# A change to a kernel

A Trainium2 kernel in raw Bass. Each change is traced through the code before it is run; then its result is given, and at the end why.

## The inputs

From the reference program:

~~~python
kernel_name = 'mk_gnn_resnorm_d4_gnn_r64_1dfcb5'
~~~

The reference program's inputs, by name, type and shape:

~~~text
x: float32 [100000, 64]
src: int32 [50000]
dst: int32 [50000]
edge_type_200: int32 [50000]
edge_weight: float32 [50000]
L0_gnn_relation_embed: float32 [200, 64]
L0_gnn_W_h: float32 [64, 256]
L0_gnn_W_t: float32 [64, 256]
L0_gnn_W_r: float32 [64, 256]
L0_gnn_att_h: float32 [4, 64]
L0_gnn_att_t: float32 [4, 64]
L0_gnn_att_r: float32 [4, 64]
L0_gnn_W_o: float32 [256, 64]
L1_gnn_W: float32 [64, 64]
L1_gnn_b: float32 [64]
L1_gnn_gamma: float32 [64]
L1_gnn_beta: float32 [64]
L2_gnn_W: float32 [3, 64, 64]
L2_gnn_bias: float32 [64]
L3_gnn_W_lin: float32 [64, 64]
L3_gnn_b_lin: float32 [64]
L3_gnn_eps: float32 [1]
L3_gnn_W1: float32 [64, 64]
L3_gnn_gamma: float32 [64]
L3_gnn_beta: float32 [64]
L3_gnn_W2: float32 [64, 64]
~~~

## The kernel

This version passes the check below. Parts that the changes do not touch are left out, as marked.

~~~python
from contextlib import ExitStack, contextmanager
import concourse.bass as bass
from concourse import mybir
P = 128
N = 100000
E = 50000
D = 64
H = 4
R = 200
BLK = 256
NBLK = 392
NP = BLK * NBLK
J = NP // P
TILES = 392
EP = TILES * P
# ... lines 16 to 75 left out
def recycle(nc):
    nc.clear_and_free_semaphores(SPENT)
    SPENT.clear()
    nc.all_engine_barrier()
# ... lines 80 to 83 left out
    def sb(name, shape, dt=F32):
        return ctx.enter_context(nc.sbuf_tensor(name, shape, dt))
# ... lines 86 to 99 left out
    t.turned = sb("turned", [Q, 3, 4, BLK])
# ... lines 101 to 126 left out
def histogram(nc, t, lo, hi):
    with ExitStack() as ctx:
        def sb(name, shape, dt=F32):
            return ctx.enter_context(nc.sbuf_tensor(name, shape, dt))
# ... lines 131 to 185 left out
        def _(pe_):
# ... lines 187 to 210 left out
            for k, source in enumerate((node[:, 0], cnt[:, 1], node[:, 1])):
                for g in range(4):
                    pe_.wait_ge(chain, 26 if k == 0 else 26 + 4 * (k - 1) + g + 1)
                    for m in range(2):
                        ins = nc.tensor.transpose(ps[0:Q, 4 + g, m * P:(m + 1) * P],
                                                  source[:, m, g * Q:(g + 1) * Q], t.ident[:])
# ... lines 217 to 231 left out
def make_keys(nc, t, key, w, lo, hi, y, flip, arrays):
    with ExitStack() as ctx:
        def sb(name, shape, dt=F32):
            return ctx.enter_context(nc.sbuf_tensor(f"mk_{name}", shape, dt))
# ... lines 236 to 249 left out
        def _(sp):
            for n, a in enumerate(arrays[0:3]):
# ... lines 252 to 284 left out
def order_keys(nc, t, key, w, y, z, flip, raw):
    with ExitStack() as ctx:
        def sb(name, shape, dt=F32):
            return ctx.enter_context(nc.sbuf_tensor(f"ok_{name}", shape, dt))
# ... lines 289 to 295 left out
        chain, turned, back = sem("chain"), sem("turned"), sem("back")
# ... lines 297 to 313 left out
        def _(dve):
# ... lines 315 to 317 left out
            def exchange(split, d, source=None):
                a, b = split(side(c.n) if source is None else source[:], d)
                if source is not None:
# ... lines 321 to 369 left out
        def _(sp):
# ... lines 371 to 376 left out
            for o in range(2):
                rows = t.ordered[o, 0:EP].rearrange("(p j) -> p j", p=P)
                after = t.ordered[o, TILES:TILES + EP].rearrange("(p j) -> p j", p=P)
                sp.dma_start(raw[:, o, 1:TILES + 1], rows).then_inc(loaded, 16)
                sp.dma_start(raw[:, o, TILES + 1:TILES + 2], after[:, 0:1], allow_slow_non_contiguous=True).then_inc(loaded, 16)
                sp.dma_start(raw[1:P, o, 0:1], rows[0:P - 1, TILES - 1:TILES], allow_slow_non_contiguous=True).then_inc(loaded, 16)
            sp.wait_ge(loaded, 96)
def read_keys(nc, t, raw):
    with ExitStack() as ctx:
# ... lines 386 to 388 left out
        chain = ctx.enter_context(semaphore(nc, "rk_chain"))
# ... lines 390 to 414 left out
        def sb(name, shape, dt=F32):
            return ctx2.enter_context(nc.sbuf_tensor(name, shape, dt))
# ... lines 417 to 429 left out
    def sb(name, shape, dt=F32):
        return ctx.enter_context(nc.sbuf_tensor(name, shape, dt))
# ... lines 432 to 464 left out
def segment_scan(nc, t, name, factor, adds, outs, reverse, biggest=False):
    C = len(adds)
# ... lines 467 to 471 left out
    with ExitStack() as ctx:
        ends = ctx.enter_context(nc.sbuf_tensor(f"{name}_ends", [P, 2, C], F32))
        across = ctx.enter_context(nc.sbuf_tensor(f"{name}_across", [C, 4, P], F32))
        into = ctx.enter_context(nc.sbuf_tensor(f"{name}_into", [P, C], F32))
        whole = ctx.enter_context(nc.sbuf_tensor(f"{name}_whole", [P, 1], F32))
        ps = ctx.enter_context(nc.psum_tensor(f"{name}_ps", [P, 3, 512], F32))
        chain = ctx.enter_context(semaphore(nc, f"{name}_chain"))
        turned = ctx.enter_context(semaphore(nc, f"{name}_turned"))
        block = ctx.enter_context(nc.Block())
        @block.vector
        def _(dve):
# ... lines 483 to 498 left out
            c.link(nc.vector.tensor_copy(into[:], ps[:, 2, 0:C]))
            for k in range(C):
                c.link(nc.vector.tensor_tensor_scan(way(outs[k]), way(factor), way(adds[k]), into[:, k:k + 1],
# ... lines 502 to 509 left out
def to_tiles(nc, t, name, rows, outs):
    F = len(rows)
    with ExitStack() as ctx:
# ... lines 513 to 515 left out
        turned = ctx.enter_context(semaphore(nc, f"{name}_turned"))
# ... lines 517 to 536 left out
def edge_fields(nc, t):
    with ExitStack() as ctx:
        def sb(name, shape, dt=F32):
            return ctx.enter_context(nc.sbuf_tensor(name, shape, dt))
# ... lines 541 to 554 left out
        with ExitStack() as c2:
            ps = c2.enter_context(nc.psum_tensor("field_ps", [P, 3, 512], F32))
            chain = c2.enter_context(semaphore(nc, "field_chain"))
# ... lines 558 to 560 left out
            turned = c2.enter_context(semaphore(nc, "firsts_turned"))
# ... lines 562 to 584 left out
            def _(dve):
# ... lines 586 to 591 left out
                for k, runs in enumerate((t.runs_s, t.runs_t)):
                    nc.vector.tensor_tensor(runs[:, 1:TILES], keys[:, k, 2:TILES + 1], keys[:, k, 1:TILES], ALU.is_equal)
                    c.link(nc.vector.memset(runs[:, 0:1], 0.0))
                for k, (last, put) in enumerate(((t.last_s, t.put_s), (last_t, t.put_t))):
# ... lines 596 to 612 left out
                for k, (span, node) in enumerate(((t.span_s, t.fix_node_s), (t.span_t, t.fix_node_t))):
                    first, after = keys[:, k, 1:2], keys[:, k, TILES + 1:TILES + 2]
# ... lines 615 to 623 left out
                    c.link(nc.vector.tensor_tensor(a, first, after, ALU.is_equal))
# ... lines 625 to 635 left out
    with ExitStack() as ctx:
        tmp = ctx.enter_context(nc.sbuf_tensor("dinv_tmp", [P, 2, TILES], F32))
        chain = ctx.enter_context(semaphore(nc, "dinv_chain"))
        root = ctx.enter_context(semaphore(nc, "dinv_root"))
# ... lines 640 to 664 left out
def weights(nc, ctx, t, w):
    def sb(name, shape, dt=F32):
        return ctx.enter_context(nc.sbuf_tensor(name, shape, dt))
# ... lines 668 to 686 left out
    with ExitStack() as c2:
# ... lines 688 to 705 left out
        def part(table, m):
            return table.rearrange("(p j) w -> p j w", p=P)[:, m * (J // XC):(m + 1) * (J // XC), :]
# ... lines 708 to 716 left out
        for h in (0, 1):
            half = slice(h * D, (h + 1) * D)
            loads.append((wo4[half], w["L0_gnn_W_o"].rearrange("(h k) d -> k h d", h=H)))
            for n, a in enumerate((w["L1_gnn_W"], w["L2_gnn_W"][0], w["L2_gnn_W"][2], w["L3_gnn_W1_T"], w["L3_gnn_W2_T"])):
                loads.append((stack[half, n, :], a))
            for n, a in enumerate((w["L1_gnn_b"], w["L2_gnn_bias"], w["L3_gnn_b_lin"])):
                loads.append((brow[0:1, n, half], a))
            for n, a in enumerate((w["L3_gnn_gamma"], w["L3_gnn_beta"])):
                loads.append((t.gb3[half, n:n + 1], a.rearrange("o d -> d o")))
            for n, a in enumerate((w["L0_gnn_att_h"], w["L0_gnn_att_t"], w["L0_gnn_att_r"])):
# ... lines 727 to 823 left out
def edge_scores(nc, t, x):
    with ExitStack() as ctx:
        def sb(name, shape, dt=F32):
            return ctx.enter_context(nc.sbuf_tensor("sc_" + name, shape, dt))
# ... lines 828 to 843 left out
        gathered, turned, xt_ready = sems("gathered"), sems("turned"), sems("xt_ready")
# ... lines 845 to 886 left out
        def _(act):
            @skewed(act, PAIRS, 1)
            def _(ago):
                for i, u in ago(1):
                    for q in range(4):
# ... lines 892 to 894 left out
                        for b, (lo, hi) in enumerate(parts):
# ... lines 896 to 899 left out
                    for b, (lo, hi) in enumerate(parts):
# ... lines 901 to 903 left out
        def _(dve):
# ... lines 905 to 908 left out
            def _(ago):
                for i, u in ago(0):
# ... lines 911 to 913 left out
                    for b, (lo, hi) in enumerate(parts):
# ... lines 915 to 927 left out
        def _(pe):
            @skewed(pe, PAIRS, 1)
            def _(ago):
# ... lines 931 to 937 left out
                for i, u in ago(1):
                    pe.wait_ge(xt_ready[u], i + 1)
                    def project(q):
# ... lines 941 to 943 left out
                        for b, (lo, hi) in enumerate(parts):
# ... lines 945 to 947 left out
                    def score(q):
# ... lines 949 to 952 left out
                        for b, (lo, hi) in enumerate(parts):
# ... lines 954 to 965 left out
                    for b, (lo, hi) in enumerate(parts):
# ... lines 967 to 970 left out
def edge_softmax(nc, t):
    with ExitStack() as ctx:
        def sb(name, shape, dt=F32):
            return ctx.enter_context(nc.sbuf_tensor("sm_" + name, shape, dt))
# ... lines 975 to 1012 left out
        with ExitStack() as c2:
            chain = c2.enter_context(semaphore(nc, "sm_chain"))
# ... lines 1015 to 1021 left out
def edge_pass(nc, t, name, kind, runs, span, fix, table=None, idx=None, put=None, target=None):
    heads = kind in ("heads", "heads_out")
    W = H * D if heads else D
    G = table.shape[1] if table is not None else 0
    O = target.shape[1]
    turned = kind in ("heads_out", "cheb2")
    C = {"heads_out": 2, "cheb2": 1}.get(kind, 0)
# ... lines 1029 to 1033 left out
    banks = kind == "heads" and table is not None
    with ExitStack() as ctx:
        def sb(n, shape, dt=F32):
            return ctx.enter_context(nc.sbuf_tensor(f"{name}_{n}", shape, dt))
# ... lines 1038 to 1051 left out
        if table is not None:
            got = sb("got", [P, RING, CT, G])
        if heads and table is not None:
# ... lines 1055 to 1092 left out
        def _(pool):
            def gather(n):
# ... lines 1095 to 1103 left out
                for c in range(CT):
                    at = bass.IndirectOffsetOnAxis(idx[:, n * CT + c:n * CT + c + 1], 0)
                    if heads:
                        pool.indirect_dma_start(out=got[:, u, c, :], out_offset=None, in_=table, in_offset=at,
                                                bounds_check=EP - 1, oob_is_err=False).then_inc(gathered[u], 16)
                    else:
                        pool.indirect_dma_start(out=got[:, u, c, :], out_offset=None, in_=table, in_offset=at
# ... lines 1111 to 1118 left out
            if table is None:
                payload_rows(nc, t, t.raw, 1, range(UNDER_HOP), t.got_t)
            if table is not None:
# ... lines 1122 to 1151 left out
        def _(dve):
# ... lines 1153 to 1156 left out
            if heads and table is not None:
# ... lines 1158 to 1161 left out
            def _(ago):
                for i, u in ago(0):
                    at = bass.ds(order(i, u) * CT, CT)
                    if table is not None:
# ... lines 1166 to 1168 left out
                    if heads:
# ... lines 1170 to 1172 left out
                        if table is None:
# ... lines 1174 to 1208 left out
                    if kind == "gin":
                        dve.wait_ge(gt_done, order(i, u) + 1)
                        wait(dve, lin_done, order(i, u) - 1)
                        for b, (lo, hi) in enumerate(parts):
# ... lines 1213 to 1252 left out
        def _(act):
            if kind == "gin":
                act.dma_start(lin[D:D + 1, :], t.b_lin).then_inc(setup, 16)
            if heads and table is not None:
# ... lines 1257 to 1260 left out
            def _(i):
                for u in range(RING):
# ... lines 1263 to 1270 left out
                    if heads and table is not None:
# ... lines 1272 to 1282 left out
                    if turned:
                        act.wait_ge(rt_done, order(i, u) + 1)
                        past(act, product, i, u, 1)
                        for m in range(C):
                            for b, (lo, hi) in enumerate(parts):
# ... lines 1288 to 1332 left out
def attention(nc, t):
    recycle(nc)
    tables = (t.edges_a, t.edges_b)
    edge_pass(nc, t, "hop0", "heads", t.runs_s, t.span_s, t.fix_edge, target=tables[0])
    for k in range(1, 4):
        recycle(nc)
        a, b = tables[(k - 1) % 2], tables[k % 2]
        edge_pass(nc, t, f"hop{k}", "heads", t.runs_s, t.span_s, t.fix_edge, table=a, idx=t.next_col, target=b)
    recycle(nc)
    edge_pass(nc, t, "hop4", "heads_out", t.runs_s, t.span_s, t.fix_node_s, table=tables[1], idx=t.next_col, put=t.put_s, target=t.sum0)
T = 14
# ... lines 1344 to 1346 left out
def chunk(table, i, u, width=D):
    return table[0:NP, :].rearrange("(p j) w -> p j w", p=P)[:, bass.ds((i * 2 + u) * T, T), 0:width]
# ... lines 1349 to 1352 left out
def dense_pass(nc, t, name, kind, src, add, weight, outs, bias=None, x1=None):
    gathered_in = kind in ("round", "join")
    with ExitStack() as ctx:
        def sb(n, shape, dt=F32):
            return ctx.enter_context(nc.sbuf_tensor(f"{name}_{n}", shape, dt))
# ... lines 1358 to 1370 left out
        if bias is not None:
            biases = 2 if kind == "join" else 1
# ... lines 1373 to 1375 left out
        banks = 1 if kind == "join" else 2
# ... lines 1377 to 1379 left out
        turned, gt_ready, product = sems("turned"), sems("gt_ready"), sems("product")
# ... lines 1381 to 1384 left out
        if kind == "join":
# ... lines 1386 to 1400 left out
        deep = {"first": 5, "cheb": 5, "round": 7, "join": 9}[kind]
        @block.sync
        def _(sp):
            @skewed(sp, STEPS, deep)
            def _(ago):
# ... lines 1406 to 1414 left out
                if kind == "join":
# ... lines 1416 to 1440 left out
        def _(pool):
# ... lines 1442 to 1446 left out
            @skewed(pool, STEPS, SHIFT if kind != "join" else JOIN + 1)
            def _(ago):
# ... lines 1449 to 1456 left out
                if gathered_in:
                    for i, u in ago(SHIFT):
                        pool.wait_ge(scaled[u], i + 1)
                        nc.gpsimd.tensor_tensor(v[:, u], v[:, u], per_feature((beta if kind == "join" else t.beta1)[:]),
# ... lines 1461 to 1467 left out
        def _(dve):
            if bias is not None:
                c = Chain(dve, bias_chain)
                if kind == "join":
# ... lines 1472 to 1475 left out
                    blocks += [(grow[:, q], t.rows[0:1, bias, q], t.gamma1[0:1], gmean[0:1, 2 + n:3 + n])
                               for n, (_, q) in enumerate(halves)]
# ... lines 1478 to 1501 left out
            @skewed(dve, STEPS, {"first": SHIFT, "cheb": NORM, "round": SHIFT, "join": JOIN}[kind])
            def _(ago):
# ... lines 1504 to 1508 left out
                if kind == "join":
# ... lines 1510 to 1528 left out
                for i, u in ago(NORM):
# ... lines 1530 to 1536 left out
                    if kind == "join":
# ... lines 1538 to 1568 left out
                if kind == "join":
# ... lines 1570 to 1581 left out
        def _(pe):
            if bias is not None:
                ins = nc.tensor.matmul(ps_t[0:3, 0, 0:P], t.ones[0:1, 0:3], t.rows[0:1, bias, :], start=True, stop=True)
                if kind == "join":
# ... lines 1586 to 1590 left out
            def _(ago):
                for i, u in ago(TURN):
# ... lines 1593 to 1596 left out
                    if kind == "join":
# ... lines 1598 to 1604 left out
                for i, u in ago(PROD):
# ... lines 1606 to 1615 left out
                    if kind == "join":
# ... lines 1617 to 1620 left out
                    if kind == "join":
# ... lines 1622 to 1624 left out
        def _(act):
            @skewed(act, STEPS, JOIN if kind == "join" else NORM)
            def _(ago):
# ... lines 1628 to 1630 left out
                if kind == "join":
# ... lines 1632 to 1634 left out
                for i, u in ago(TURN):
                    act.wait_ge(turned[u], i + 1)
                    wait(act, (g_product if kind == "join" else product)[u], i)
# ... lines 1638 to 1647 left out
                if kind == "join":
# ... lines 1649 to 1652 left out
def node_degrees(nc, t):
    with ExitStack() as c2:
# ... lines 1655 to 1657 left out
        chain = c2.enter_context(semaphore(nc, "deg_chain"))
        root = c2.enter_context(semaphore(nc, "deg_root"))
# ... lines 1660 to 1688 left out
        def sb(n, shape, dt=F32):
            return ctx.enter_context(nc.sbuf_tensor(f"bn_{n}", shape, dt))
# ... lines 1691 to 1700 left out
        loaded, g_ready, turned, gt_ready, product = sems("loaded"), sems("g_ready"), sems("turned"), sems("gt_ready"), sems("product")
# ... lines 1702 to 1779 left out
        def sb(n, shape, dt=F32):
            return ctx.enter_context(nc.sbuf_tensor(f"last_{n}", shape, dt))
# ... lines 1782 to 1873 left out
CHUNKS = TILES // T
OWN = D + 3
def round_tensors(nc, ctx, t):
    def sb(name, shape, dt=F32):
        return ctx.enter_context(nc.sbuf_tensor(name, shape, dt))
# ... lines 1879 to 1884 left out
    shared = sb("payload_or_bias_rows", [P, CHUNKS, P])
# ... lines 1886 to 1899 left out
    t.own1 = dram("own1", [NP, D + 2])
    t.xt1 = dram("xt1", [NP, D + 2])
    t.state = [None] + [dram(f"state{k}", [NP + EP + P, D]) for k in (1, 2, 3)]
# ... lines 1903 to 1905 left out
def round_weights(nc, t, w):
    with ExitStack() as ctx:
        def sb(n, shape, dt=F32):
            return ctx.enter_context(nc.sbuf_tensor("rw_" + n, shape, dt))
# ... lines 1910 to 1913 left out
        rows = sb("rows", [1, 8, D])
        split, rest = sb("split", [3, 3, D], BF16), sb("rest", [3, 3, D])
        ps = ctx.enter_context(nc.psum_tensor("rw_ps", [P, 2, 512], F32))
        blank, padded, loaded, chain, turned, spread, kept, placed = (sem(n) for n in (
            "blank", "padded", "loaded", "chain", "turned", "spread", "kept", "placed"))
        block = ctx.enter_context(nc.Block())
        @block.sync
        def _(sp):
            sp.wait_ge(blank, 1)
            for k in (1, 2, 3):
                sp.dma_start(t.state[k][NP + EP:NP + EP + P, :], t.tail[:, 0:D]).then_inc(padded, 16)
            sp.dma_start(t.x2[NP:NP + P, :], t.tail[:]).then_inc(padded, 16)
            for h in range(2):
                half = slice(h * D, (h + 1) * D)
                sp.dma_start(cols[half, 0:1], w["L1_gnn_gamma"].rearrange("o d -> d o"), allow_slow_non_contiguous=True).then_inc(loaded, 16)
                sp.dma_start(cols[half, 1:2], w["L1_gnn_beta"].rearrange("o d -> d o"), allow_slow_non_contiguous=True).then_inc(loaded, 16)
            sp.wait_ge(chain, 26)
            sp.dma_start(t.bias_scratch.rearrange("(o r) d -> o r d", o=1), rows[:, 0:6, :]).then_inc(kept, 16)
            sp.wait_ge(kept, 16)
            for k in range(3):
                for n in range(T):
                    sp.dma_start(t.bt[2 * n:2 * n + 2, k, n * D:(n + 1) * D], t.bias_scratch[2 * k:2 * k + 2, :]).then_inc(placed, 16)
            sp.wait_ge(placed, 16 * 3 * T)
            sp.wait_ge(padded, 64)
        @block.tensor
        def _(pe):
            pe.wait_ge(loaded, 64)
            nc.tensor.matmul(ps[0:1, 0, 0:D], cols[0:D, 1:2], t.dense1[0:D, 0:D], start=True, stop=True).then_inc(turned, 1)
            pe.wait_ge(chain, 26)
            for k, row in enumerate((1, 6, 7)):
                ins = nc.tensor.matmul(ps[0:3, 1, k * D:(k + 1) * D], t.ones[0:1, 0:3], rows[:, row, :], start=True, stop=True)
            ins.then_inc(spread, 1)
        @block.vector
        def _(dve):
            nc.vector.memset(t.tail[:], 0.0).then_inc(blank, 1)
            nc.vector.memset(t.bt[:], 0.0)
            nc.vector.memset(t.gw[:], 0.0)
            nc.vector.memset(t.ones3[:], 1.0)
            c = Chain(dve, chain)
            c.link(nc.vector.memset(rows[:], 0.0))
            dve.wait_ge(loaded, 64)
            c.link(nc.vector.tensor_scalar(t.dense1g[:], t.dense1[:], cols[:, 0:1], None, ALU.mult))
            dve.wait_ge(turned, 1)
            c.link(nc.vector.tensor_copy(rows[:, 2, :], ps[0:1, 0, 0:D]))
            c.link(nc.vector.tensor_copy(rows[:, 1, :], t.rows[0:1, 0, 0:D]))
            c.link(nc.vector.tensor_copy(rows[:, 3, :], t.rows[0:1, 0, 0:D]))
            c.link(nc.vector.tensor_tensor(rows[:, 6, :], rows[:, 2, :], rows[:, 3, :], ALU.add))
            halves = [(slice(h * D, (h + 1) * D), slice(h * D, (h + 1) * D)) for h in range(2)]
            made = [(t.gw[p, q], t.dense1g[p, q], t.gamma1[p], mean[p, 0:1]) for p, q in halves]
            made += [(rows[:, 4 + n, :], rows[:, 2 + n, :], t.gamma1[0:1], mean[0:1, 1 + n:2 + n]) for n in range(2)]
            for out, given, gamma, m in made:
                c.link(nc.vector.tensor_tensor(out, given, gamma, ALU.mult))
                c.link(nc.vector.tensor_reduce(m, out, AX.X, ALU.add))
                c.link(nc.vector.tensor_scalar(m, m, 1.0 / D, None, ALU.mult))
                c.link(nc.vector.tensor_scalar(out, out, m, None, ALU.subtract))
            c.link(nc.vector.tensor_tensor(rows[:, 7, :], rows[:, 4, :], rows[:, 5, :], ALU.add))
            c.link(nc.vector.tensor_reduce(mean[:, 4:5], t.beta1[:], AX.X, ALU.add))
            c.link(nc.vector.tensor_scalar(mean[:, 4:5], mean[:, 4:5], 1.0 / D, None, ALU.mult))
            c.link(nc.vector.tensor_scalar(t.beta_c[:], t.beta1[:], mean[:, 4:5], None, ALU.subtract))
            dve.wait_ge(spread, 1)
            for m in range(3):
                c.link(nc.vector.tensor_copy(rest[:, 0, :], ps[0:3, 1, m * D:(m + 1) * D]))
                for k in range(3):
                    c.link(nc.vector.tensor_copy(split[:, k, :], rest[:, k, :]))
                    if k < 2:
                        c.link(nc.vector.tensor_tensor(rest[:, k + 1, :], rest[:, k, :], split[:, k, :], ALU.subtract))
                c.link(nc.vector.tensor_scalar(rest[:, 0, :], split[:, 0, :], t.ident[0:3, 0:1], None, ALU.mult))
                for k in (1, 2):
                    c.link(nc.vector.scalar_tensor_tensor(rest[:, k, :], split[:, k, :], t.ident[0:3, k:k + 1],
# ... lines 1983 to 1995 stand in the diff
        def sem(n):
            return ctx.enter_context(semaphore(nc, f"{name}_{n}"))
        def sems(n, count=2):
            return [sem(f"{n}{u}") for u in range(count)]
        def psum(n, shape):
            return ctx.enter_context(nc.psum_tensor(f"{name}_{n}", shape, F32))
        got = sb("got", [P, 4, CT, G])
        acc = sb("acc", [P, 2, T, CW])
        mine = sb("own", [P, 2, T, OWN if first else D])
        gx = sb("gx", [P, 2, T, D])
        runs_now = sb("runs_now", [P, 2, T])
        rows_now = sb("rows_now", [2 * T, 2, P])
        if first:
# ... lines 2009 to 2015 stand in the diff
        yt = sb("yt", [P, 2, T, D + 1 if tjoin else D])
        if nps:
            y = sb("y", [P, 2, T, D + 1 if njoin else D])
        if joins:
            x1, r = (sb(n, [P, 2, T, D]) for n in ("x1", "r"))
            v, rsq = (sb(n, [P, T, D]) for n in ("v", "rsq"))
            rstat = sb("rstat", [P, 2, 4, T])
            ps_g = psum("ps_g", [P, 2, 1024])
        ps_t = psum("ps_t", [P, nb, 1024])
        ps_v = psum("ps_v", [P, nb, 1024])
        gathered, linked, copied = sems("gathered", 4), sem("linked"), sems("copied", 4)
        own_ok, runs_ready, g_ready = sems("own_ok"), sems("runs_ready"), sems("g_ready")
        own_made, q_ready, s_ready, own_used = sems("own_made"), sems("q_ready"), sems("s_ready"), sems("own_used")
        own_stored, g_stored, cols_ready, rows_ready = sems("own_stored"), sems("g_stored"), sems("cols_ready"), sems("rows_ready")
        rows_turned, cleared = sems("rows_turned"), sem("cleared")
        in0_ok, y_stored = sems("in0_ok", units), sems("y_stored", units)
        turned, gt_ready, product, sq_ready, summed = (sems(n) for n in ("turned", "gt_ready", "product", "sq_ready", "summed"))
        var_ready, root_ready, inv_ready, fac_ready = (sems(n) for n in ("var_ready", "root_ready", "inv_ready", "fac_ready"))
        y_ready = sems("y_ready", units)
        if joins:
            x1_ok, scaled, shifted, r_ready, rsq_ready, r_summed, r_var, r_root, r_inv = (sems(n, units) for n in (
                "x1_ok", "scaled", "shifted", "r_ready", "rsq_ready", "r_summed", "r_var", "r_root", "r_inv"))
        if tjoin:
            put_done = sems("put_done")
        sp_passed = sem("sp_passed")
        block = ctx.enter_context(nc.Block())
        TURN, PROD, NORM = (1, 2, 3) if nps else (0, 0, 0)
        JOIN = NORM + 2 if joins and nps else NORM
        SQUARE = JOIN - 1 if nps else JOIN
        DEEP = JOIN + 1 if nps else JOIN
        def is_t(u):
            return u % (nps + 1) == nps
        def sub(u):
            return u // (nps + 1)
        def joined(u):
            return tjoin if is_t(u) else njoin
        def order(i, u):
            return i * (units // 2) + u // 2
        def back(i, u, n):
            return i + (u - n) // units if (u - n) // units else i, (u - n) % units
        def valid(i):
            return not isinstance(i, int) or i >= 0
        def after(eng, stage, i, u):
            if valid(i):
                eng.wait_ge(stage[u % 2], order(i, u) + 1)
        def after_join(eng, stage, i, u):
            if valid(i):
                eng.wait_ge(stage[u], i + 1)
        def back_to(i, u, step, kind):
            i, u = back(i, u, step)
            while not kind(u):
                i, u = back(i, u, step)
            return i, u
        def n_back(i, u, n):
            for _ in range(n):
                i, u = back_to(i, u, 1, lambda w: not is_t(w))
            return i, u
# ... lines 2073 to 2083 stand in the diff
            return tab[base:base + EP, :].rearrange("(p j) w -> p j w", p=P)[:, columns(i, s), 0:width]
        def main_product(u):
            if not joins:
                return ps_v[:, u % 2, 0:TD]
            return ps_v[:, 0, 0:TD] if joined(u) else ps_g[:, u % 2, 0:TD]
        def tiles(flat):
            return flat.rearrange("p (t d) -> p t d", t=T)
        @block.gpsimd
        def _(pool):
            idx = t.t_row_s if first else t.comb_src
            def gather(j):
                i, s, at = j // 2, j % 2, (first_chunk + j) * T
                if first:
                    wait(pool, own_stored[s], i * 16)
                    for c in range(T):
                        pool.indirect_dma_start(out=mine[:, s, c, 0:D + 2], out_offset=None, in_=own,
                                                in_offset=bass.IndirectOffsetOnAxis(t.t_row_d[:, at + c:at + c + 1], 0)
                                                ).then_inc(own_ok[s], 16)
                for b in range(2):
                    n = 2 * s + b
                    if first:
                        wait(pool, copied[n], i)
                    else:
                        wait(pool, linked, (i * 4 + n - 3) * CT)
                    for c in range(b * CT, (b + 1) * CT):
                        pool.indirect_dma_start(out=got[:, n, c - b * CT, :], out_offset=None, in_=table,
                                                in_offset=bass.IndirectOffsetOnAxis(idx[:, at + c:at + c + 1], 0)
                                                ).then_inc(gathered[n], 16)
            def scatter(j):
                i, s, at = j // 2, j % 2, (first_chunk + j) * T
                pool.wait_ge(y_ready[s * (nps + 1) + nps], i + 1)
                for c in range(T):
                    pool.indirect_dma_start(out=t_out, out_offset=bass.IndirectOffsetOnAxis(t.put_t[:, at + c:at + c + 1], 0),
                                            in_=yt[:, s, c, :], in_offset=None, bounds_check=NP - 1,
                                            oob_is_err=False).then_inc(put_done[s], 16)
            for j in range(chunks + 1):
                if j < chunks:
                    gather(j)
                if tjoin and j > 0:
                    scatter(j - 1)
            if tjoin:
                for s in range(2):
                    pool.wait_ge(put_done[s], steps * 16 * T)
        @block.sync
        def _(sp):
            @staged(sp, steps, units, DEEP)
            def _(ago):
# ... lines 2131 to 2137 stand in the diff
                        wait(sp, g_ready[s], i)
                        sp.sem_inc(sp_passed, 1)
                        sp.dma_start(mine[:, s], edges(own, i, s, D, NP)).then_inc(own_ok[s], 16)
                for i, u in ago(TURN):
                    s = sub(u)
                    if is_t(u):
                        sp.wait_ge(g_ready[s], i + 1)
                        sp.sem_inc(sp_passed, 1)
                        sp.dma_start(edges(t.g_rows, i, s, D), gx[:, s]).then_inc(g_stored[s], 16)
                        if first:
                            sp.wait_ge(own_used[s], i + 1)
                            sp.sem_inc(sp_passed, 1)
                            sp.dma_start(edges(t.own_t, i, s, OWN), mine[:, s]).then_inc(own_stored[s], 16)
                for i, u in ago(PROD):
                    if joined(u):
                        after_join(sp, r_ready, *back_to(i, u, 2, joined))
                        sp.sem_inc(sp_passed, 1)
                        source = edges(t.own_t, i, sub(u), D) if is_t(u) else nodes(t.own1, i, u, D)
                        sp.dma_start(x1[:, slot(u)], source).then_inc(x1_ok[u], 16)
                for i, u in ago(DEEP):
                    s = sub(u)
                    if is_t(u) and not tjoin:
                        sp.wait_ge(y_ready[u], i + 1)
                        sp.sem_inc(sp_passed, 1)
                        sp.dma_start(edges(t_out, i, s, D, NP), yt[:, s]).then_inc(y_stored[u], 16)
                    elif not is_t(u):
                        sp.wait_ge(y_ready[u], i + 1)
                        sp.sem_inc(sp_passed, 1)
                        sp.dma_start(nodes(n_out, i, u, D + 1 if njoin else D), y[:, slot(u)]).then_inc(y_stored[u], 16)
            for u in range(units):
                if not (is_t(u) and tjoin):
                    sp.wait_ge(y_stored[u], steps * 16)
            for s in range(2):
                sp.wait_ge(g_stored[s], steps * 16)
                if first:
                    sp.wait_ge(own_stored[s], steps * 16)
        @block.vector
        def _(dve):
            def half(i, s, b):
                n = 2 * s + b
                dve.wait_ge(gathered[n], (i + 1) * 16 * CT)
                if b == 0:
                    dve.wait_ge(runs_ready[s], i + 1)
                    wait(dve, g_ready[s], i)
                for c in range(CT):
                    at = b * CT + c
                    before = acc[:, s, at - 1, :] if at else acc[:, 1 - s, T - 1, :]
                    if isinstance(i, int) and i == 0 and s == 0 and at == 0:
                        before = t.tail[:, 0:CW]
                    wait(dve, linked, (i * 4 + n) * CT + c)
                    nc.vector.scalar_tensor_tensor(acc[:, s, at, :], before, runs_now[:, s, at:at + 1], got[:, n, c, 0:CW],
                                                   ALU.mult, ALU.add).then_inc(linked, 1)
                if first:
                    nc.vector.tensor_copy(t.comb_src[:, bass.ds((first_chunk + i * 2 + s) * T + b * CT, CT)],
                                          got[:, n, :, D + 1]).then_inc(copied[n], 1)
            def finish(i, u):
                s = sub(u)
                at = columns(i, s)
                dve.wait_ge(own_ok[s], (i + 1) * 16 * (T if first else 1))
                wait(dve, g_stored[s], i * 16)
                after(dve, turned, i - 1, u)
                dve.wait_ge(linked, (i * 4 + 2 * s + 2) * CT)
                if first:
                    dis = mine[:, s, :, D]
                    wait(dve, rows_ready[s], i)
                    nc.vector.scalar_tensor_tensor(gx[:, s], mine[:, s, :, 0:D], 1.0, per_node(dis), ALU.mult,
                                                   ALU.mult).then_inc(own_made[s], 1)
                    nc.vector.reciprocal(q[:, s], dis).then_inc(q_ready[s], 1)
                    nc.vector.tensor_copy(t.dis_t[:, at], dis)
# ... lines 2207 to 2217 left out
            def y_free(i, u):
                if is_t(u) and tjoin:
                    wait(dve, put_done[sub(u)], i * 16 * T)
# ... lines 2221 to 2226 left out
            def result(i, u):
                return yt[:, sub(u)] if is_t(u) else y[:, slot(u)]
            if first_chunk == 0:
                nc.vector.memset(t.tail[:], 0.0).then_inc(cleared, 1)
                dve.wait_ge(cleared, 1)
            def variance(i, u):
                k = u % 2
                after(dve, sq_ready, i, u)
                nc.vector.tensor_reduce(stat[:, k, 0, :], sq[:, k], AX.X, ALU.add).then_inc(summed[k], 1)
                after(dve, summed, i, u)
                if is_t(u):
                    nc.vector.scalar_tensor_tensor(stat[:, k, 1, :], stat[:, k, 0, :], 1.0 / D, t.epsdeg_t[:, columns(i, sub(u))],
# ... lines 2239 to 2241 left out
            def norm(i, u):
                k, s = u % 2, sub(u)
                after(dve, root_ready, i, u)
                nc.vector.reciprocal(stat[:, k, 3, :], stat[:, k, 2, :]).then_inc(inv_ready[k], 1)
                after(dve, inv_ready, i, u)
# ... lines 2247 to 2268 left out
            def r_norm(i, u):
                if joined(u):
# ... lines 2271 to 2275 left out
                    dinv = t.dinv_t[:, columns(i, sub(u))] if is_t(u) else t.dinv[:, bass.ds(n_chunk(i, u) * T, T)]
# ... lines 2277 to 2279 left out
            def front(i, u):
                if is_t(u):
                    if nps == 0:
                        half(i, sub(u), 0)
                    half(i, sub(u), 1)
                    finish(i, u)
                elif is_t(u + 1):
                    half(i, sub(u), 0)
            @staged(dve, steps, units, JOIN)
            def _(ago):
                order_of_work = ((NORM, variance), (JOIN, r_variance), (0, front), (NORM, norm), (JOIN, r_norm))
                if nps == 0:
# ... lines 2292 to 2295 left out
            dve.wait_ge(linked, chunks * T)
            nc.vector.tensor_copy(t.tail[:, 0:CW], acc[:, 1, T - 1, :])
        @block.tensor
        def _(pe):
            @staged(pe, steps, units, PROD)
            def _(ago):
                for i, u in ago(TURN):
                    k, s = u % 2, sub(u)
# ... lines 2304 to 2309 left out
                    after(pe, gt_ready, *back(i, u, nb))
# ... lines 2311 to 2318 left out
                for i, u in ago(PROD):
                    k, s = u % 2, sub(u)
                    after(pe, gt_ready, i, u)
                    if is_t(u):
                        pe.wait_ge(rows_ready[s], i + 1)
                    plain = first if is_t(u) else n_in is t.own1
                    outs = [(main_product(u), t.dense1 if plain else t.dense1g, 0 if plain else 1)]
                    if joined(u):
                        outs.append((ps_g[:, k, 0:TD], t.gw, 2))
                        after(pe, sq_ready, *back_to(i, u, 1, joined))
# ... lines 2329 to 2346 left out
        def _(act):
            def fetch(i, s):
                base = (first_chunk + i * 2 + s) * T
# ... lines 2350 to 2354 left out
            def refetch(i, u):
                if is_t(u):
                    fetch(i + 1, sub(u))
            def root(i, u):
                k = u % 2
                after(act, var_ready, i, u)
# ... lines 2361 to 2365 left out
            def take_turned(i, u):
                k = u % 2
                after(act, turned, i, u)
                after(act, product, *back(i, u, 2))
                if is_t(u):
                    kept = t.rows_t[:, bass.ds(first_chunk + i * 2 + sub(u), 1), :].rearrange("k o p -> k (o p)")
                    if first:
                        act.wait_ge(rows_turned[sub(u)], i + 1)
                        nc.scalar.copy(kept, ps_t[0:2 * T, u % nb, TD:TD + P])
                        kept = ps_t[0:2 * T, u % nb, TD:TD + P]
                    nc.scalar.copy(rows_now[:, sub(u)], kept).then_inc(rows_ready[sub(u)], 1)
                nc.scalar.copy(gt[:, k], ps_t[:, u % nb, 0:TD]).then_inc(gt_ready[k], 1)
            def square(i, u):
                k = u % 2
                after(act, product, i, u)
                after(act, summed, *back(i, u, 2))
# ... lines 2382 to 2389 left out
            def _(ago):
                order_of_work = ((TURN, refetch), (NORM, root), (JOIN, root_r), (TURN, take_turned), (PROD, square), (SQUARE, square_r))
                if nps == 0:
# ... lines 2393 to 2396 left out
def fix_pass(nc, t, name, kind, t_out):
    first, join = kind == "first", kind == "join"
    W = D + 1 if first else D
    which = {"first": 0, "mid": 1, "join": 1}[kind]
    with ExitStack() as ctx:
        def sb(n, shape, dt=F32):
            return ctx.enter_context(nc.sbuf_tensor(f"{name}_{n}", shape, dt))
# ... lines 2404 to 2410 left out
        y = sb("y", [P, D + 1 if join else D])
        ps = ctx.enter_context(nc.psum_tensor(f"{name}_ps", [P, 5, 512], F32))
        got, chain, into, turned, copied, rows_turned, rows_ok, product, squared, root, done = (sem(n) for n in (
            "got", "chain", "into", "turned", "copied", "rows_turned", "rows_ok", "product", "squared", "root", "done"))
        block = ctx.enter_context(nc.Block())
        links = {"first": 7, "mid": 1, "join": 1}[kind]
        @block.gpsimd
        def _(pool):
# ... lines 2419 to 2423 left out
            pool.wait_ge(chain, links + (10 if join else 6))
            rows = t.fix_node_t if join else t.fix_into
            pool.indirect_dma_start(out=t_out, out_offset=bass.IndirectOffsetOnAxis(rows[:, 0:1], 0), in_=y[:], in_offset=None
# ... lines 2427 to 2429 left out
        def _(pe):
            nc.tensor.matmul(ps[:, 0, 0:W], t.span_t[:], t.tail[:, 0:W], start=True, stop=True).then_inc(into, 1)
# ... lines 2432 to 2438 left out
                pe.wait_ge(rows_ok, 1)
            wts = t.dense1 if first else t.dense1g
            nc.tensor.matmul(ps[:, 3, 0:D], t.fix_rows[:], t.bt[0:2, which, 0:D], start=True, stop=False, skip_group_check=True)
            ins = nc.tensor.matmul(ps[:, 3, 0:D], gt[:], wts[0:D, 0:D], start=False, stop=True, skip_group_check=True)
            if join:
                nc.tensor.matmul(ps[:, 4, 0:D], t.fix_rows[:], t.bt[0:2, 2, 0:D], start=True, stop=False, skip_group_check=True)
                ins = nc.tensor.matmul(ps[:, 4, 0:D], gt[:], t.gw[0:D, 0:D], start=False, stop=True, skip_group_check=True)
            ins.then_inc(product, 1)
        @block.scalar
        def _(act):
            act.wait_ge(turned, 1)
            nc.scalar.copy(gt[:], ps[0:D, 2, 0:P]).then_inc(copied, 1)
            if first:
                act.wait_ge(rows_turned, 1)
                nc.scalar.copy(t.fix_rows[:], ps[0:2, 1, 0:P]).then_inc(rows_ok, 1)
            act.wait_ge(product, 1)
            nc.scalar.activation(sq[:], ps[:, 3, 0:D], ACT.Square).then_inc(squared, 1)
            act.wait_ge(chain, links + 2)
            nc.scalar.activation(stat[:, 2:3], stat[:, 1:2], ACT.Sqrt).then_inc(root, 1)
            if join:
                act.wait_ge(chain, links + 6)
                nc.scalar.activation(sq[:], v[:], ACT.Square).then_inc(squared, 1)
                act.wait_ge(chain, links + 8)
                nc.scalar.activation(stat[:, 6:7], stat[:, 5:6], ACT.Sqrt).then_inc(root, 1)
        @block.vector
        def _(dve):
            c = Chain(dve, chain)
            dve.wait_ge(into, 1)
            dve.wait_ge(got, 32 if first else 16)
            if first:
                dis = t.fix_own[:, D:D + 1]
                c.link(nc.vector.tensor_copy(stat[:, 0:1], t.fix_edge_t[:]))
                c.link(nc.vector.tensor_scalar(t.fix_into[:], stat[:, 0:1], float(NP), None, ALU.add))
                c.link(nc.vector.reciprocal(t.fix_q[:, 1:2], dis))
                c.link(nc.vector.tensor_tensor(t.fix_q[:, 0:1], t.fix_own[:, D + 2:D + 3], ps[:, 0, D:D + 1], ALU.add))
                c.link(nc.vector.tensor_tensor(t.fix_eps[:], t.fix_q[:, 1:2], t.fix_q[:, 1:2], ALU.mult))
                c.link(nc.vector.tensor_scalar(t.fix_eps[:], t.fix_eps[:], EPS, None, ALU.mult))
            c.link(nc.vector.tensor_tensor(g[:], g[:], ps[:, 0, 0:D], ALU.add))
            dve.wait_ge(squared, 1)
            c.link(nc.vector.tensor_reduce(stat[:, 0:1], sq[:], AX.X, ALU.add))
            c.link(nc.vector.scalar_tensor_tensor(stat[:, 1:2], stat[:, 0:1], 1.0 / D, t.fix_eps[:], ALU.mult, ALU.add))
            dve.wait_ge(root, 1)
            c.link(nc.vector.reciprocal(stat[:, 3:4], stat[:, 2:3]))
            if not join:
                c.link(nc.vector.tensor_tensor(stat[:, 3:4], stat[:, 3:4], t.fix_own[:, D:D + 1], ALU.mult))
                c.link(nc.vector.tensor_copy(v[:], ps[:, 3, 0:D]))
                c.link(nc.vector.tensor_scalar(y[:], v[:], stat[:, 3:4], None, ALU.mult))
            else:
                c.link(nc.vector.tensor_scalar(v[:], ps[:, 4, 0:D], stat[:, 3:4], None, ALU.mult))
                c.link(nc.vector.tensor_tensor(v[:], v[:], t.beta_c[:], ALU.add))
                c.link(nc.vector.tensor_tensor(v[:], v[:], t.fix_own[:, 0:D], ALU.add))
                dve.wait_ge(squared, 2)
                c.link(nc.vector.tensor_reduce(stat[:, 4:5], sq[:], AX.X, ALU.add))
                c.link(nc.vector.tensor_scalar(stat[:, 5:6], stat[:, 4:5], 1.0 / D, EPS, ALU.mult, ALU.add))
                dve.wait_ge(root, 2)
                c.link(nc.vector.reciprocal(stat[:, 7:8], stat[:, 6:7]))
                nc.vector.tensor_copy(y[:, D:D + 1], t.fix_own[:, D + 1:D + 2])
                c.link(nc.vector.tensor_scalar(y[:, 0:D], v[:], stat[:, 7:8], None, ALU.mult))
def target_rows(nc, t):
    with ExitStack() as ctx:
        mask, part_of = (ctx.enter_context(nc.sbuf_tensor(f"tr_{n}", [P, 2, TILES], F32)) for n in ("choice", "choice_parts"))
        source = ctx.enter_context(nc.sbuf_tensor("tr_source", [P, TILES], F32))
        chain = ctx.enter_context(semaphore(nc, "tr_chain"))
        block = ctx.enter_context(nc.Block())
        @block.vector
        def _(dve):
            c = Chain(dve, chain)
            choose(nc, c, t, 1, t.raw, 1, ((0, source[:]),), mask, part_of)
            nc.vector.tensor_copy(t.t_row_s[:, 0:TILES], source[:])
# ... lines 2508 to 2523 stand in the diff
    fix_pass(nc, t, "fix4", "join", t.x2)
def node_tensors(nc, ctx, t):
    def sb(name, shape, dt=F32):
        return ctx.enter_context(nc.sbuf_tensor(name, shape, dt))
    def dram(name, shape, dt=F32):
        return nc.dram_tensor(name, shape, dt).ap()
    t.dis = sb("dis", [P, J])
    t.dinv = sb("dinv", [P, J])
    t.real = sb("real", [P, J])
    t.bn = sb("bn", [P, 2])
    t.x2 = dram("x2", [NP + P, D + 1])
    t.x3 = dram("x3", [NP, D])
    t.z1t = dram("z1t", [2 * STEPS, P, TD])
def four_layers(nc, w, out):
    SPENT.clear()
    with ExitStack() as ctx:
        t = tensors(nc, ctx)
        add_tensors(nc, ctx, t)
        node_tensors(nc, ctx, t)
        round_tensors(nc, ctx, t)
        constants(nc, t)
        sort_edges(nc, ctx, t, w)
        round_weights(nc, t, w)
        edge_fields(nc, t)
        edge_scores(nc, t, w["x"])
        edge_softmax(nc, t)
        attention(nc, t)
        recycle(nc)
        node_degrees(nc, t)
        dense_pass(nc, t, "first", "first", w["x"], t.sum0, t.dense0, [t.own1, t.xt1])
        gcn_rounds(nc, t)
        recycle(nc)
        edge_pass(nc, t, "cheb1", "cheb1", t.runs_s, t.span_s, t.fix_edge, table=t.x2, idx=t.t_col, target=t.cheb_rows)
        recycle(nc)
        edge_pass(nc, t, "cheb2", "cheb2", t.runs_s, t.span_s, t.fix_node_s, table=t.cheb_rows, idx=t.next_col, put=t.put_s, target=t.sum_s)
        recycle(nc)
        dense_pass(nc, t, "chebd", "cheb", t.x2, t.sum_s, t.dense2, [t.x3], bias=1)
        recycle(nc)
        edge_pass(nc, t, "gin", "gin", t.runs_s, t.span_s, t.fix_node_s, table=t.x3, idx=t.t_col, put=t.put_s, target=t.sum_s)
        recycle(nc)
        gin_first(nc, t, t.x3, t.sum_s, t.z1t)
        gin_last(nc, t, t.x3, t.z1t, out)
def kernel(**inputs):
    import numpy as np
    import concourse.bacc as bacc
    from concourse.bass_utils import run_bass_kernel_spmd
    a = {k: np.asarray(v) for k, v in inputs.items()}
    def halves(v, pad):
        out = np.full(EP, pad, v.dtype)
        out[:E] = v
        return np.ascontiguousarray(out.reshape(2, P, HCOL).transpose(1, 0, 2).reshape(P, TILES))
    x = np.zeros((NP, D), a["x"].dtype)
    x[:N] = a["x"]
    arrays = {"x": x, "src": halves(a["src"], N), "dst": halves(a["dst"], N),
              "etype": halves(a["edge_type_200"], 0), "weight": halves(a["edge_weight"], 0)}
    for k, v in a.items():
        if k.startswith("L"):
            if k in ("L3_gnn_W_lin", "L3_gnn_W1", "L3_gnn_W2"):
                arrays[k + "_T"] = np.ascontiguousarray(v.T)
            else:
                arrays[k] = np.ascontiguousarray(v.reshape(1, -1) if v.ndim == 1 else v)
    nc = bacc.Bacc("TRN2", target_bir_lowering=False, num_devices=1)
    w = {}
    for name, v in arrays.items():
        w[name] = nc.dram_tensor(f"in_{name}", v.shape, mybir.dt.from_np(v.dtype), kind="ExternalInput").ap()
    out = nc.dram_tensor("out", [NP, D], F32, kind="ExternalOutput").ap()
    four_layers(nc, w, out)
    r = run_bass_kernel_spmd(nc, [{f"in_{name}": v for name, v in arrays.items()}], core_ids=[0])
    return r.results[0]["out"][:N]
~~~

## The check

Each version is built for the chip and then run in the instruction-level simulator with its race detector on. The run must end, and the outputs must be finite and agree with the reference within bounds. A version can fail by a data race, a semaphore race, a deadlock, NaN or inf, wrong values, a read of memory that it has not written, or a refusal by the build. The simulator fills memory that was never written with NaN and refuses most reads of bytes that still belong to an earlier tile.

## Change 1, to the kernel above

~~~diff
--- before.py
+++ after.py
@@ -1983,13 +1983,14 @@
                                                           rest[:, k - 1, :], ALU.mult, ALU.add))
                 c.link(nc.vector.tensor_copy(t.brow[:, m, :].rearrange("k (t d) -> k t d", t=T),
                                              rest[:, 2, :].unsqueeze(1).to_broadcast([3, T, D])))
-def round_pass(nc, t, name, first_chunk, chunks, tkind, table, own, nps, nkind, n_in, n_out, t_out):
+def round_pass(nc, t, name, first_chunk, chunks, tkind, table, own, nps, nkind, n_in, n_out, t_out, first_node=0):
     steps, units = chunks // 2, 2 * (nps + 1)
     first, tjoin, njoin = tkind == "first", tkind == "join", nps > 0 and nkind == "join"
     joins = tjoin or njoin
     G = D + 2 if first else D
     CW = D + 1 if first else D
     nb = 1 if joins else 2
+    ahead = {1: 2, 7: 7}.get(nps, 4)
     with ExitStack() as ctx:
         def sb(n, shape, dt=F32):
             return ctx.enter_context(nc.sbuf_tensor(f"{name}_{n}", shape, dt))
@@ -2009,7 +2010,7 @@
             q = sb("q", [P, 2, T])
             sq_cols = sb("sq_cols", [P, 2, T, 2])
         if nps:
-            in0 = sb("in0", [P, 4, T, D])
+            in0 = sb("in0", [P, ahead, T, D])
         gt = sb("gt", [P, 2, TD])
         sq = sb("sq", [P, 2, T, D])
         stat = sb("stat", [P, 2, 4, T])
@@ -2073,11 +2074,11 @@
         def columns(i, s):
             return bass.ds((first_chunk + i * 2 + s) * T, T)
         def n_chunk(i, u):
-            return (i * 2 + sub(u)) * nps + u % (nps + 1)
+            return (i * 2 + sub(u)) * nps + u % (nps + 1) + first_node
         def slot(u):
-            return u % (nps + 1) % 2 if nps else u % 2
+            return (sub(u) * nps + u % (nps + 1)) % 2 if nps else u % 2
         def n_slot(u):
-            return (sub(u) * nps + u % (nps + 1)) % 4
+            return (sub(u) * nps + u % (nps + 1)) % ahead
         def nodes(tab, i, u, width):
             return tab[0:NP, :].rearrange("(p j) w -> p j w", p=P)[:, bass.ds(n_chunk(i, u) * T, T), 0:width]
         def edges(tab, i, s, width, base=0):
@@ -2131,7 +2132,7 @@
                 for i, u in ago(0):
                     s = sub(u)
                     if not is_t(u):
-                        after(sp, turned, *n_back(i, u, 4))
+                        after(sp, turned, *n_back(i, u, ahead))
                         sp.sem_inc(sp_passed, 1)
                         sp.dma_start(in0[:, n_slot(u)], nodes(n_in, i, u, D)).then_inc(in0_ok[u], 16)
                     elif not first:
@@ -2508,16 +2509,17 @@
 def gcn_rounds(nc, t):
     recycle(nc)
     target_rows(nc, t)
-    round_pass(nc, t, "r1a", 0, CHUNKS // 2, "first", t.xt1, t.own1, 4, "step", t.own1, t.state[1], t.state[1])
-    recycle(nc)
-    round_pass(nc, t, "r1b", CHUNKS // 2, CHUNKS // 2, "first", t.xt1, t.own1, 4, "step", t.state[1], t.state[2], t.state[1])
+    for n, (source, into) in enumerate(((t.own1, t.state[1]), (t.state[1], t.state[2]), (t.state[2], t.state[3]))):
+        round_pass(nc, t, f"r1{'abc'[n]}", 8 * n, 8, "first", t.xt1, t.own1, 7, "step", source, into, t.state[1])
+        recycle(nc)
+    round_pass(nc, t, "r1d", 24, CHUNKS - 24, "first", t.xt1, t.own1, 0, "step", None, None, t.state[1])
     recycle(nc)
     fix_pass(nc, t, "fix1", "first", t.state[1])
     recycle(nc)
-    round_pass(nc, t, "r2", 0, CHUNKS, "mid", t.state[1], t.state[1], 2, "step", t.state[2], t.state[3], t.state[2])
+    round_pass(nc, t, "r2", 0, CHUNKS, "mid", t.state[1], t.state[1], 1, "join", t.state[3], t.x2, t.state[2])
     fix_pass(nc, t, "fix2", "mid", t.state[2])
     recycle(nc)
-    round_pass(nc, t, "r3", 0, CHUNKS, "mid", t.state[2], t.state[2], 2, "join", t.state[3], t.x2, t.state[3])
+    round_pass(nc, t, "r3", 0, CHUNKS, "mid", t.state[2], t.state[2], 1, "join", t.state[3], t.x2, t.state[3], CHUNKS)
     fix_pass(nc, t, "fix3", "mid", t.state[3])
     recycle(nc)
     round_pass(nc, t, "r4", 0, CHUNKS, "join", t.state[3], t.state[3], 0, "step", None, None, t.x2)
~~~

### Trace

**Step 1, the diff.**
- Signature: `first_node=0` is added, along with `ahead = {1: 2, 7: 7}.get(nps, 4)`.
- `in0` changes from 4 slots to `ahead` slots.
- `n_chunk` adds `first_node`. `slot` (for `y`, `x1`) and `n_slot` (for `in0`) get new formulas.
- The SP wait before loading `in0` looks back `ahead` nodes instead of 4.
- `gcn_rounds`: three r1 passes of 8 chunks with nps 7, then r1d with 4 chunks and nps 0. r2 and r3 get nps 1 and kind "join", each doing half of x2.

**Step 2, coverage.** CHUNKS = 392/14 = 28 and J = 784, so there are 56 node chunks.
- r1a/b/c: steps 4, and 4·2·7 = 56 node chunks each. Edge chunks are 0-7, 8-15, 16-23. r1d has 24-27, steps 2.
- r2: steps 14, 14·2·1 = 28 node chunks, 0-27. r3 adds `first_node` = 28, giving 28-55.

Each node chunk and each edge chunk is handled exactly once per round.

**Step 3, DRAM dataflow.** Node rows go own1 → state1 (r1a) → state2 (r1b) → state3 (r1c), then r2/r3 write x2. The same three steps and a join happened before. Is state3 complete before r2 reads it? r1c and a `recycle` with an all-engine barrier precede it. r2's table state1 needs node rows (r1a) and edge rows (r1a-r1d plus fix1); all are earlier. r3's table state2 needs r1b, r2 and fix2. r3 reads state3 node rows below NP and stores edge rows from NP, which are disjoint. r4's scatter into x2 follows both halves.

**Step 4, `in0` slots.** For nps 7, `n_slot` = (7·sub + r) % 7 = r. Unit 8 (slot 0) looks back 7 nodes: 6,5,...,0 gives unit 0, slot 0. Unit 0 of step i goes 14,13,...,8 in step i-1 (15 is t and is skipped): slot 0. For nps 1, unit 0 has slot 0 and unit 2 slot 1; back 2 nodes is (i-1, same u). The wrap is clean: 14 % 7 = 0 and 2 % 2 = 0. Could two loads on one `in0_ok[u]` be in flight? Under nps 1 the load waits `turned` for (i-1, u), which has consumed the earlier load. That closes it.

**Step 5, `turned` counts.** `order(i, u)` = i·units/2 + u//2, on `stage[u % 2]`. With units 16 or 4, both t units are odd (7, 15 or 1, 3), where nps 4 had 4 and 9. Does any printed line equate k with s? `finish` uses s for gx, q and the per-s semaphores; `variance` and `norm` use k for stat and sq. `order` counts units of one parity, 8 or 2 per step, so the values stay exact. No mix-up appears.

**Step 6, `slot` under nps 7.** Nodes 0..6 give 0,1,0,1,0,1,0; nodes 8..14 give 1,0,1,0,1,0,1; the next step begins at 0. That strictly alternates, as the previous nps 4 and 2 did. The old formula would have given 0 to both unit 6 and unit 8. The `y_free` node lines are left out; a two-node look-back fits both formulas.

**Step 7, `x1` under nps 1.** Unit 0 uses slot 0 and unit 2 slot 1. The load runs `after_join(sp, r_ready, *back_to(i, u, 2, joined))`. Load (i,0) waits for (i-1,2), and load (i,2) waits for (i,0). Slot 1's previous reader (i-1,2) was waited for at (i,0) on the same SP stream; slot 0's reader (i-1,0) at (i-1,2). Each reuse is covered by a full `r_ready` wait. At i = 0, unit 0 goes back to i = -1 and `valid` skips it; unit 2 waits for `r_ready[0]` ≥ 1. No cycle: that norm is at lag 3 of unit 0, tick 3, while this load is at tick 4.

**Step 8, join lags.** NORM 3, JOIN 5, DEEP 6 with units 4, so a lag now exceeds one step (formerly 6 against 6). Norm of v runs at tick v+3 and r_norm at v+5. Same-slot nodes are four units apart, so v-4 finished at v+1; its store comes at v+2. `r`, if slotted alike, is free. The body of `staged` is left out; `dense_pass` gives the related `skewed` a depth of 5, though that does not prove `staged`. This stays a residual risk, not a finding.

**Step 9, PSUM.** In r2/r3, nb = 1: ps_t 2 banks, ps_v 2, ps_g 4, total 8. Nodes always write `ps_g[:, 0]` and ps_v; t units always `ps_g[:, 1]`. ps_v reuse waits `sq_ready` of `back_to(i, u, 1, joined)`: u = 0 goes to 3 (t), then 2 of i-1, which is right. `take_turned` waits `product` two units back before reusing gt. Without joins, ps_t 4 and ps_v 4 again make 8. The ps_g release waits are in the left-out lines.

**Step 10, r1d: first with nps 0.** This pairing is new. TURN, PROD, NORM, JOIN, DEEP are 0; `in0` and `y` are not made. All units satisfy `is_t`, so no printed node branch touches them. `slot` keeps its u % 2 arm. `first_chunk` 24 is nonzero, so tail is kept, and (0,0,0) starts from `t.tail[:, 0:CW]`, left by r1c at the same CW = 65. Trip: pool gathers mine and got; DVE runs half 0, half 1, finish; SP waits `g_ready`, `own_used`, then `y_ready`. At i = 1 pool waits `own_stored` ≥ 16, issued by SP in unit i = 0 after `own_used`; DVE waits `g_stored` ≥ 16, also issued. `main_product` is `ps_v[:, u % 2]`. The act and dve orders for nps 0 are left out, but r4 already uses those branches with lag 0. No printed wait points forward.

**Step 11, recurrence.** `front` for nps 1: unit 0 does half 0 of s = 0, unit 1 half 1 then finish, units 2 and 3 likewise. `linked` reaches 14 after s = 0 and 28 after s = 1, matching (i·4 + 2s + 2)·7. Final: 28·14 = 392 = `chunks * T`.

**Step 12, space and semaphores.** For nps 7, `in0` takes 7·14·64·4 = 25,088 B, up 10,752. Printed buffers of that pass sum to about 85 KB; the old r3 held about 95 KB (in0 14,336, x1, r, v, rsq besides the rest) with the same persistent tensors. Semaphores printed for nps 7: about 101, against 125 in old r3. `recycle` follows each r1 pass. Both fit below a load already accepted.

**Step 13, weighing.** No certain fault was met. The riskiest new accesses are the two-slot reuse of `x1` and `y` under nps 1, closed for `x1` by `after_join(sp, r_ready, *back_to(i, u, 2, joined))`, and the first/nps-0 pairing, closed by `own_stored` and `g_stored`. What remains is the hidden helper handling a lag longer than a step, and left-out waits that might assume an even nps. The forecast is that the version passes; if not, a race or deadlock in r2 is the likeliest first failure.

Verdict before the run: it passes the check (chance of passing: 77 in 100).

### Result

The version passed the check. It also gave the right result on a Trainium2 chip.

## Why change 1 passed

A near version failed with a data race:

~~~text
RaceCondition: Single-core race (core 0)
WRITE(r1a_in0) without proper synchronization with prior op READ(r1a_in0) which is PE instruction #5840, but this WRITE is only synchronized with PE instructions through #5839. The current op is SDMA packets on HWDGE queue of SP (qSPDynamicHW) engines 0,1,2,3,4,5,6,7,8,9,10,11,12,13,14,15 (#1059 on engine 0).
Prior Instruction I-20646 :  PE Matmult wait:S[r1a_gt_ready1]>=6 out=[dt.float32@r1a_ps_t_set+1024:[[2048, 128], [1, 128]]] in=[dt.float32@ident_set:[[128, 128], [1, 128]], dt.float32@r1a_in0_set:[[3584, 128], [1, 128]]] start_tensor_calc=True stop_tensor_calc=True is_transpose=True tile_size=(128, 128) tile_position=(0, 0) 
[cut]
~~~

From that version to this one:

~~~diff
--- before.py
+++ after.py
@@ -1991,5 +1991,5 @@
     CW = D + 1 if first else D
     nb = 1 if joins else 2
-    ahead = 2 if nps == 1 else 4
+    ahead = {1: 2, 7: 7}.get(nps, 4)
     with ExitStack() as ctx:
         def sb(n, shape, dt=F32):
@@ -2077,7 +2077,5 @@
             return (i * 2 + sub(u)) * nps + u % (nps + 1) + first_node
         def slot(u):
-            if nps == 1:
-                return sub(u)
-            return u % (nps + 1) % 2 if nps else u % 2
+            return (sub(u) * nps + u % (nps + 1)) % 2 if nps else u % 2
         def n_slot(u):
             return (sub(u) * nps + u % (nps + 1)) % ahead
~~~

The riskiest reuse is `in0` in the r1a to r1c passes, where `nps` is 7. SP reloads a slot after waiting for `turned` of the node `ahead` places back. That wait protects the slot only if the node found is the slot's last user or a later node, and a step has 14 nodes.

In the near version `ahead` is 4 for `nps` 7. The message's row of 3584 elements is 4·14·64. 14 % 4 = 2, yet unit 0 of step 1 writes slot 0. The wait reaches unit 11 (node 10, slot 2), so `turned1` ≥ 6. Slot 0 was last read for unit 13 (node 12), which signals only at 7.

The PE read in the message waits for `r1a_gt_ready1` ≥ 6. That is `after(pe, gt_ready, *back(i, u, nb))` for unit 13 at step 0. The message does not name the writing load; it is likely that of unit 0, step 1.

`ahead = {1: 2, 7: 7}.get(nps, 4)` keeps it right. 14 % 7 = 0, so seven nodes back from unit 0 is unit 8, slot 0. For `nps` 1, 2 % 2 = 0. The old `nps` 4 pass had 8 nodes a step, which 4 divides. The old `nps` 2 passes had 4. The rule comes from the code and the message.

The trace in hindsight. The forecast was right. Step 4 decided it: it traced unit 0 back to unit 8, slot 0, and checked that both wraps are clean.

Step 6 is false in "a two-node look-back fits both formulas". With the old formula at `nps` 7, units 6 and 8 share slot 0, while two nodes back from unit 8 is unit 5, slot 1. The new `slot` alternates and does fit. The near version kept the old one for `nps` 7, but the message shown names only `in0`, so what it does to `y` is not shown.

Steps 6, 8, 9 and 10 leaned on left-out lines: `y_free`, the body of `staged`, the `ps_g` release waits, and the orders for `nps` 0. Step 7 also needs the unprinted reader of `x1`. The result settles the doubts about lags longer than a step and the first pass with `nps` 0 for this version in the check.

To carry over. When the number of nodes per step changes in a ring indexed modulo its depth within each step, check that the depth divides that number, or that the look-back wait across the step boundary still lands on the last user of the same slot or on a later node.
